# A change to a kernel

A Trainium2 kernel in Tile. Each change is traced through the code before it is run; then its result is given, and at the end why.

## The inputs

The reference program's inputs, by name, type and shape:

~~~text
L0_attn_x: float32 [8, 256, 128]
L0_attn_in_w: float32 [256, 128]
L0_attn_in_b: float32 [256]
L0_attn_conv_w: float32 [256, 1, 4]
L0_attn_conv_b: float32 [256]
L0_attn_xp_w: float32 [32, 256]
L0_attn_xp_b: float32 [32]
L0_attn_out_w: float32 [128, 16]
L0_attn_out_b: float32 [128]
L0_ffn_w1_w: float32 [512, 128]
L0_ffn_w1_s: float32 [512]
L0_ffn_w2_w: float32 [512, 128]
L0_ffn_w2_s: float32 [512]
L0_ffn_h1_w: float32 [512, 512]
L0_ffn_h1_s: float32 [512]
L0_ffn_h2_w: float32 [512, 512]
L0_ffn_h2_s: float32 [512]
L0_ffn_w3_w: float32 [128, 512]
L0_ffn_w3_s: float32 [128]
L1_attn_wq: float32 [128, 1024]
L1_attn_wk: float32 [128, 1024]
L1_attn_wv: float32 [128, 1024]
L1_attn_wo: float32 [1024, 128]
L1_attn_W1: float32 [16, 64, 64]
L1_attn_b1: float32 [16, 1, 64]
L1_attn_theta: float32 [16, 64, 1]
L1_attn_theta_bias: float32 [16, 1, 1]
L1_attn_alpha: float32 [64]
L1_attn_gamma: float32 [16, 1, 64]
L1_attn_beta: float32 [16, 1, 64]
L1_ffn_gate_w: float32 [8, 128]
L1_ffn_gate_b: float32 [8]
L1_ffn_w1: float32 [8, 128, 512]
L1_ffn_b1: float32 [8, 512]
L1_ffn_w2: float32 [8, 512, 128]
L1_ffn_b2: float32 [8, 128]
L1_ffn_sw1: float32 [128, 512]
L1_ffn_sb1: float32 [512]
L1_ffn_sw2: float32 [512, 128]
L1_ffn_sb2: float32 [128]
~~~

## The kernel

This version passes the check below.

~~~python
from contextlib import ExitStack
import numpy as np
import concourse.bacc as bacc
import concourse.bass as bass
import concourse.tile as tile
from concourse import mybir
from concourse._compat import with_exitstack
from concourse.bass_utils import run_bass_kernel_spmd
from concourse.masks import make_identity
F32 = mybir.dt.float32
AF = mybir.ActivationFunctionType
ALU = mybir.AluOpType
AX = mybir.AxisListType
P = 128
B, S, D = 8, 256, 128
NS = 16
DI = 256
FF = 512
H, HD, K = 16, 64, 64
HH = H // 2
NCH = S // K
NBP = B // 2
HC = H * HD
E = 8
NE = E + 1
TB = NBP * P
NT = NCH * NBP
NJ = 2 * B * S // P + E - 1
GJ = 3
NG = NJ // GJ
CAP = B * S
NXG = E * CAP + (NJ - 2 * B * S // P) * P
SLOTS = (0, 2, 3, 5, 1, 4)
EARLY, ROUTE = 8, 5
FFN = ((0, 8), (1, 8), (2, 8), (3, 8), (4, 2))
SHARED = ((5, 2), (13, 2), (14, 4), (15, 4), (16, 4))
ROUTED = ((6, 6), (7, 6), (8, 6), (9, 6), (10, 6), (11, 6), (12, 4))
FETCHES = ((13, 8), (14, 8), (15, 8), (16, 8))
C_EW2, C_EB1, C_EB2 = FF, 2 * FF, 2 * FF + 4
NEW = C_EB2 + D
I32 = mybir.dt.int32
C_INB, C_CW, C_CB = 0, 2, 10
C_W1S, C_W2S, C_H1S, C_H2S = 12, 16, 20, 24
C_ALPHA, C_INVK = 28, 29
NCOL = C_INVK + 1
R_XPB, R_OUTB, R_GB = 0, 32, 160
NRA = 184
R_B1, R_BE = 0, HC
R_G, R_TH = 0, HC
@with_exitstack
def tile_two_layers(ctx: ExitStack, tc: tile.TileContext, t: dict, out: bass.AP):
    nc = tc.nc
    const = ctx.enter_context(tc.tile_pool(name="const", bufs=1))
    small = ctx.enter_context(tc.tile_pool(name="small", bufs=2))
    ps1 = ctx.enter_context(tc.tile_pool(name="ps1", bufs=4, space=bass.MemoryType.PSUM))
    ps2 = ctx.enter_context(tc.tile_pool(name="ps2", bufs=2, space=bass.MemoryType.PSUM))
    side = {}
    side_ctx = ExitStack()
    side["ffn"] = side_ctx.enter_context(tc.tile_pool(name="ffn", bufs=1, side="right"))
    def bank(name):
        return ps1.tile([P, 512], F32, tag="bank", name=name)
    def two_banks(name):
        return ps2.tile([P, 2, 512], F32, tag="two", name=name)
    def resident(name, shape):
        return const.tile(shape, F32, tag=name, name=name)
    def resident_i(name, shape):
        return const.tile(shape, I32, tag=name, name=name)
    def load(name, shape, pool=const):
        sb = pool.tile(shape, F32, tag=name, name=name)
        nc.sync.dma_start(out=sb, in_=t[name])
        return sb
    ident = resident("ident", [P, P])
    make_identity(nc, ident)
    neg_half = resident("neg_half", [P, H])
    nc.gpsimd.memset(neg_half, -0.5)
    block_ones = resident("block_ones", [P, P])
    nc.gpsimd.memset(block_ones, 0.0)
    nc.gpsimd.memset(block_ones[0:64, 0:64], 1.0)
    nc.gpsimd.memset(block_ones[64:128, 64:128], 1.0)
    earlier = resident("earlier", [P, P])
    nc.gpsimd.memset(earlier, 1.0)
    nc.gpsimd.affine_select(
        out=earlier, in_=earlier, compare_op=ALU.is_gt, fill=0.0, base=0, pattern=[[1, P]],
        channel_multiplier=-1,
    )
    all_ones = resident("all_ones", [P, P])
    nc.gpsimd.memset(all_ones, 1.0)
    restart = resident("restart", [P, E, NBP])
    nc.gpsimd.memset(restart, 1.0)
    nc.gpsimd.memset(restart[:, :, 0:1], 0.0)
    rank = resident("rank", [P, E])
    room = resident("room", [P, E])
    free = resident("free", [P, E])
    for e in range(E):
        nc.gpsimd.memset(rank[:, e : e + 1], float(E - e))
        nc.gpsimd.memset(room[:, e : e + 1], float(e * CAP))
        nc.gpsimd.memset(free[:, e : e + 1], float(e * CAP))
    x1 = [resident(f"x1_{n}", [P, NBP, D]) for n in range(NCH)]
    xnT = [resident(f"xnT_{n}", [P, NBP, P]) for n in range(NCH)]
    xg_dram = tc.dram_tile([NXG, D], F32, name="xg_dram")
    yg_dram = tc.dram_tile([NJ * P, D], F32, name="yg_dram")
    turn = []
    def transfer(**what):
        ins = nc.gpsimd.indirect_dma_start(**what).ins
        tc.add_manual_dep(
            ins, turn[0].name,
            mybir.DependencyInfo(mybir.DependencyClass.NoSync, mybir.DependencyReason.DATA),
            reason="in turn",
        )
        return ins
    def rsqrt(dst, src, scale, eps, width):
        v = small.tile([P, H], F32, tag="rs_v", name="rs_v")
        nc.gpsimd.tensor_scalar(v[:, :width], src, scale, eps, ALU.mult, ALU.add)
        turn[:] = [nc.gpsimd.tensor_tensor(dst, v[:, :width], neg_half[:, :width], ALU.pow).ins]
    pending = []
    def later(f):
        pending.append(f)
    def flush():
        now, pending[:] = pending[:], []
        for f in now:
            f()
    def flush_all():
        while pending:
            flush()
    def ln_stats(src):
        st = small.tile([P, NBP, 6], F32, tag="ln_st", name="ln_st")
        mv = small.tile([P, NBP, 2], F32, tag="ln_mv", name="ln_mv")
        for i in range(NBP):
            nc.vector.bn_stats(st[:, i, :], src[:, i, :])
            nc.vector.bn_aggr(mv[:, i, :], st[:, i, :])
        rstd = small.tile([P, NBP], F32, tag="ln_r", name="ln_r")
        rsqrt(rstd, mv[:, :, 1], 1.0, 1e-5, NBP)
        return mv, rstd
    def ln_apply_T(src, stats, xn, dstT):
        mv, rstd = stats
        pt = bank("ln_pt").rearrange("p (i q) -> p i q", i=NBP)
        for i in range(NBP):
            nc.vector.tensor_scalar(
                xn[:, i, :], src[:, i, :], mv[:, i, 0:1], rstd[:, i : i + 1], ALU.subtract, ALU.mult
            )
            nc.tensor.transpose(pt[:, i, :], xn[:, i, :], ident)
        nc.scalar.copy(dstT, pt)
    ffn = side["ffn"]
    nc.sync.dma_start(out=x1[0], in_=t["x"][0])
    cols = load("cols", [P, NCOL])
    w1 = load("w1", [P, FF], ffn)
    w2 = load("w2", [P, FF], ffn)
    rows_a = resident("rows_a", [P, NRA])
    nc.sync.dma_start(out=rows_a, in_=t["rows_a"].partition_broadcast(P))
    slot = resident_i("slot", [P, NT, 2])
    slot_f = resident("slot_f", [P, NT, 2])
    wgt = resident("wgt", [P, NT, 2])
    eta = resident("eta", [P, NCH, NBP, H])
    te = resident("te", [P, 1])
    kc = resident("kc", [P, D])
    gw = resident("gw", [P, E + H])
    ready = []
    def scatter(tt, k, rows):
        ins = transfer(
            out=xg_dram,
            out_offset=bass.IndirectOffsetOnAxis(ap=slot[:, tt, k : k + 1], axis=0),
            in_=rows,
            in_offset=None,
        )
        tc.declare_no_dep(ins, group="scatter", reason="distinct rows")
        tc.add_to_no_dep_group("scatter", ins)
    def ffn_steps(n):
        s = {}
        def first(m):
            if m == 0:
                s["g"] = ffn.tile([P, 4, TB], F32, tag="g", name="g", bufs=2)
            ms = slice(m * P, (m + 1) * P)
            p1 = bank("p1")
            nc.tensor.matmul(p1, lhsT=w1[:, ms], rhs=xnT[n], start=True, stop=True)
            p2 = bank("p2")
            nc.tensor.matmul(p2, lhsT=w2[:, ms], rhs=xnT[n], start=True, stop=True)
            gs = ffn.tile([P, TB], F32, tag="gs", name="gs", bufs=2)
            nc.scalar.activation(gs, p1, AF.Silu, scale=cols[:, C_W1S + m : C_W1S + m + 1])
            later(
                lambda: nc.vector.scalar_tensor_tensor(
                    s["g"][:, m, :], p2, cols[:, C_W2S + m : C_W2S + m + 1], gs, ALU.mult, ALU.mult
                )
            )
        def hidden(w, c, src, dst, m):
            if m == 0:
                s[dst] = ffn.tile([P, 4, TB], F32, tag="g", name=dst, bufs=2)
            pm = bank("pm")
            for k in range(4):
                nc.tensor.matmul(
                    pm, lhsT=w[:, k, m * P : (m + 1) * P], rhs=s[src][:, k, :],
                    start=(k == 0), stop=(k == 3),
                )
            nc.scalar.activation(s[dst][:, m, :], pm, AF.Gelu, scale=cols[:, c + m : c + m + 1])
        def mix(half):
            if half == 0:
                s["po"] = bank("po0")
                nc.tensor.matmul(
                    s["po"], lhsT=ysp[:, n].rearrange("p x k -> p (x k)"),
                    rhs=out_w.rearrange("p b d -> p (b d)"), start=True, stop=False,
                )
            for bp in (2 * half, 2 * half + 1):
                for k in range(4):
                    nc.tensor.matmul(
                        s["po"][:, bp * D : (bp + 1) * D], lhsT=s["g2"][:, k, bp * P : (bp + 1) * P],
                        rhs=w3[:, k, :], start=False, stop=(bp == NBP - 1 and k == 3),
                    )
            if half == 1:
                later(residual)
        def residual():
            nc.vector.tensor_tensor(
                x1[n], x1[n], s["po"].rearrange("p (b d) -> p b d", b=NBP), ALU.add
            )
            s["stats"] = ln_stats(x1[n])
            later(norm)
        def norm():
            s["xn"] = const.tile([P, NBP, D], F32, tag="xn1", name="xn1")
            ln_apply_T(x1[n], s["stats"], s["xn"], xnT[n])
            nc.gpsimd.tensor_tensor(x1[n], x1[n], kc[:, None, :].to_broadcast([P, NBP, D]), ALU.add)
            later(gates)
        def gates():
            s["pg"] = bank("pg")[:, : NBP * (E + H)].rearrange("p (b c) -> p b c", b=NBP)
            for bp in range(NBP):
                nc.tensor.matmul(s["pg"][:, bp, :], lhsT=xnT[n][:, bp, :], rhs=gw, start=True, stop=True)
            later(scores)
        def scores():
            sg = small.tile([P, NBP, E + H], F32, tag="sg", name="sg")
            nc.vector.tensor_tensor(
                sg, s["pg"], rows_a[:, None, R_GB : R_GB + E + H].to_broadcast([P, NBP, E + H]), ALU.add
            )
            nc.scalar.activation(sg, sg, AF.Sigmoid)
            later(lambda: rates(sg))
        def rates(sg):
            nc.vector.tensor_scalar(eta[:, n], sg[:, :, E : E + H], te, None, ALU.mult)
            s["s"] = sg[:, :, 0:E]
            work = ffn.tile([P, 7, NBP * E], F32, tag="rt", name="rt")
            s["w"] = [work[:, i, :] for i in range(7)]
            choose(0)
            later(lambda: choose(1))
        def t_e(ap):
            return ap.rearrange("p (t e) -> p t e", e=E)
        def e_t(ap):
            return ap.rearrange("p (e t) -> p e t", e=E)
        mine = slice(n * NBP, (n + 1) * NBP)
        def choose(k):
            shape = [P, NBP, E]
            left = t_e(s["w"][2]) if k else s["s"]
            m = wgt[:, mine, k]
            nc.vector.tensor_reduce(m, left, AX.X, ALU.max)
            eq = t_e(s["w"][k])
            nc.vector.tensor_tensor(eq, left, m.unsqueeze(2).to_broadcast(shape), ALU.is_equal)
            nc.vector.tensor_tensor(eq, eq, rank[:, None, :].to_broadcast(shape), ALU.mult)
            mr = small.tile([P, NBP], F32, tag="tk_mr", name="tk_mr")
            nc.vector.tensor_reduce(mr, eq, AX.X, ALU.max)
            nc.vector.tensor_tensor(eq, eq, mr.unsqueeze(2).to_broadcast(shape), ALU.is_equal)
            if k == 0:
                nc.vector.scalar_tensor_tensor(t_e(s["w"][2]), eq, -4.0, s["s"], ALU.mult, ALU.add)
            else:
                sel = s["w"][3]
                nc.vector.tensor_tensor(sel, s["w"][0], s["w"][1], ALU.add)
                s["pn"] = bank("pn")[:, : 2 * NBP * E].rearrange("p (a c) -> p a c", a=2)
                nc.tensor.matmul(s["pn"][:, 0, :], lhsT=all_ones, rhs=sel, start=True, stop=True)
                nc.tensor.matmul(s["pn"][:, 1, :], lhsT=earlier, rhs=sel, start=True, stop=True)
                later(find_slots)
        def find_slots():
            cnt, upto = e_t(s["w"][4]), e_t(s["w"][5])
            nc.vector.tensor_copy(cnt, t_e(s["pn"][:, 0, :]).rearrange("p t e -> p e t"))
            nc.vector.tensor_tensor_scan(
                s["w"][5], restart.rearrange("p e t -> p (e t)"), s["w"][4], 0.0, ALU.mult, ALU.add
            )
            nc.vector.tensor_tensor(cnt, upto, cnt, ALU.subtract)
            nc.vector.tensor_tensor(cnt, cnt, free.unsqueeze(2).to_broadcast([P, E, NBP]), ALU.add)
            nc.vector.tensor_tensor(free, free, upto[:, :, NBP - 1], ALU.add)
            at = t_e(s["w"][6])
            nc.vector.tensor_tensor(at, cnt.rearrange("p e t -> p t e"), t_e(s["pn"][:, 1, :]), ALU.add)
            for k in range(2):
                best = t_e(s["w"][k])
                nc.vector.tensor_tensor(best, best, at, ALU.mult)
                nc.vector.tensor_reduce(slot_f[:, mine, k], best, AX.X, ALU.add)
            nc.vector.tensor_copy(slot[:, mine, :], slot_f[:, mine, :])
            for bp in range(NBP):
                for k in range(2):
                    ready.append(lambda bp=bp, k=k: scatter(n * NBP + bp, k, s["xn"][:, bp, :]))
        return (
            [lambda m=m: first(m) for m in range(4)]
            + [lambda m=m: hidden(h1w, C_H1S, "g", "g1", m) for m in range(4)]
            + [lambda m=m: hidden(h2w, C_H2S, "g1", "g2", m) for m in range(4)]
            + [lambda half=half: mix(half) for half in range(2)]
        )
    with tc.tile_pool(name="l0", bufs=1) as l0, tc.tile_pool(name="l0b", bufs=2) as l0b:
        for n in range(1, NCH):
            nc.sync.dma_start(out=x1[n], in_=t["x"][n])
        in_w = load("in_w", [P, DI], l0)
        h1w = load("h1", [P, 4, FF], ffn)
        xp_w = l0.tile([P, 2, 2 * NS + 1], F32, tag="xp_w", name="xp_w")
        nc.gpsimd.memset(xp_w[:, :, 2 * NS : 2 * NS + 1], 1.0)
        nc.sync.dma_start(out=xp_w[:, :, 0 : 2 * NS], in_=t["xp_w"])
        h2w = load("h2", [P, 4, FF], ffn)
        nc.sync.dma_start(out=gw[:, 0:E], in_=t["gate_w"])
        wk = load("wk", [P, HC])
        rows_g = l0.tile([P, 2 * HC], F32, tag="rows_g", name="rows_g")
        nc.sync.dma_start(out=rows_g, in_=t["rows_g"].partition_broadcast(P))
        w3 = load("w3", [P, 4, D], ffn)
        w3s = l0.tile([P, D], F32, tag="w3s", name="w3s")
        nc.sync.dma_start(out=w3s, in_=t["w3s"].partition_broadcast(P))
        out_w = ffn.tile([P, NBP, D], F32, tag="out_w", name="out_w")
        nc.gpsimd.memset(out_w, 0.0)
        for par in range(2):
            for bp in range(NBP):
                r = par * 64 + bp * NS
                nc.sync.dma_start(out=out_w[r : r + NS, bp, :], in_=t["out_w"])
        wv = load("wv", [P, HC])
        rows_b = resident("rows_b", [P, 2 * HC])
        nc.sync.dma_start(out=rows_b, in_=t["rows_b"].partition_broadcast(P))
        W0 = load("W1", [P, HH, HD])
        wo = load("wo", [P, HH, D])
        wqT = load("wqT", [P, HH, D], l0)
        headT = load("headT", [P, 2, HH], l0)
        shared_w = resident("shared_w", [P, NEW])
        nc.sync.dma_start(out=shared_w, in_=t["moe_w"][E * P : NE * P, :])
        wq = load("wq", [P, HC])
        zeros = l0.tile([P, D], F32, tag="zeros", name="zeros")
        nc.gpsimd.memset(zeros, 0.0)
        nc.sync.dma_start(
            out=xg_dram.rearrange("(j p) d -> p j d", p=P),
            in_=zeros[:, None, :].to_broadcast([P, NXG // P, D]),
        )
        def layernorm0(n):
            xn = l0b.tile([P, NBP, D], F32, tag="ln_xn", name="ln_xn")
            ln_apply_T(x1[n], ln_stats(x1[n]), xn, xnT[n])
            nc.gpsimd.tensor_tensor(
                x1[n], x1[n], rows_a[:, None, R_OUTB : R_OUTB + D].to_broadcast([P, NBP, D]), ALU.add
            )
        layernorm0(0)
        steps = ffn_steps(0)
        for step in steps[:4]:
            step()
            flush()
        for n in range(1, NCH):
            layernorm0(n)
        hs = []
        for half in range(2):
            hp = l0b.tile([P, B, S + 3], F32, tag="hp", name="hp")
            nc.gpsimd.memset(hp[:, :, 0:3], 0.0)
            for n in range(NCH):
                ph = bank("ph")
                nc.tensor.matmul(
                    ph, lhsT=in_w[:, half * P : (half + 1) * P], rhs=xnT[n], start=True, stop=True
                )
                nc.scalar.activation(
                    hp[:, :, 3 + n * K : 3 + (n + 1) * K],
                    ph.rearrange("p (b k) -> p b k", b=B),
                    AF.Identity,
                    bias=cols[:, C_INB + half : C_INB + half + 1],
                )
            hc = l0.tile([P, B, S], F32, tag=f"hc_{half}", name=f"hc_{half}")
            cw = C_CW + 4 * half
            nc.vector.tensor_scalar(
                hc, hp[:, :, 3 : 3 + S], cols[:, cw + 3 : cw + 4],
                cols[:, C_CB + half : C_CB + half + 1], ALU.mult, ALU.add,
            )
            for j in range(3):
                nc.vector.scalar_tensor_tensor(
                    hc, hp[:, :, j : j + S], cols[:, cw + j : cw + j + 1], hc, ALU.mult, ALU.add
                )
            nc.scalar.activation(hc, hc, AF.Silu)
            hs.append(hc)
        nc.vector.tensor_tensor(
            w3, w3, w3s[:, None, :].to_broadcast([P, 4, D]), ALU.mult
        )
        for step in steps[4:12]:
            step()
        pab = bank("pab").rearrange("p (a j q) -> p a j q", a=2, j=2)
        abT = l0.tile([P, 2, 2, P], F32, tag="abT", name="abT")
        for j in range(2):
            pxp = bank("pxp")[:, : B * (2 * NS + 1)].rearrange("p (b c) -> p b c", b=B)
            for b in range(B):
                for half in range(2):
                    nc.tensor.matmul(
                        pxp[:, b, :], lhsT=hs[half][:, b, j * P : (j + 1) * P], rhs=xp_w[:, half, :],
                        start=(half == 0), stop=(half == 1),
                    )
            xp = l0b.tile([P, B, 2 * NS], F32, tag="xp", name="xp")
            nc.vector.tensor_tensor(
                xp, pxp[:, :, 0 : 2 * NS],
                rows_a[:, None, R_XPB : R_XPB + 2 * NS].to_broadcast([P, B, 2 * NS]), ALU.add,
            )
            ab = l0b.tile([P, 2, 2, NBP, NS], F32, tag="ab", name="ab")
            by_parity = "p (bp par) s -> p par bp s"
            ea = l0b.tile([P, B, NS], F32, tag="ea", name="ea")
            nc.scalar.activation(ea, xp[:, :, 0:NS], AF.Exp)
            nc.scalar.activation(ab[:, 0], ea.rearrange(by_parity, par=2), AF.Exp, scale=-1.0)
            nc.scalar.activation(ea, xp[:, :, NS : 2 * NS], AF.Silu)
            nc.vector.tensor_tensor(
                ea, ea, pxp[:, :, 2 * NS : 2 * NS + 1].to_broadcast([P, B, NS]), ALU.mult
            )
            nc.vector.tensor_copy(ab[:, 1], ea.rearrange(by_parity, par=2))
            for a in range(2):
                nc.tensor.transpose(pab[:, a, j, :], ab[:, a].rearrange("p x y s -> p (x y s)"), ident)
        nc.scalar.copy(abT, pab)
        ys = l0.tile([P, S], F32, tag="ys", name="ys")
        nc.vector.tensor_tensor_scan(
            ys, abT[:, 0].rearrange("p j q -> p (j q)"), abT[:, 1].rearrange("p j q -> p (j q)"),
            0.0, ALU.mult, ALU.add,
        )
        ysp = ffn.tile([P, NCH, 2, K], F32, tag="ysp", name="ysp")
        nc.gpsimd.memset(ysp, 0.0)
        for par in range(2):
            r = slice(par * 64, par * 64 + 64)
            nc.vector.tensor_copy(ysp[r, :, par, :], ys[r, :].rearrange("p (n k) -> p n k", n=NCH))
        th = rows_g[:, R_TH : R_TH + HC]
        nc.vector.tensor_tensor(th, th, wk, ALU.mult)
        nc.vector.tensor_reduce(
            gw[:, E : E + H], th.rearrange("p (h d) -> p h d", h=H), AX.X, ALU.add
        )
        nc.vector.tensor_scalar(
            te, cols[:, C_INVK : C_INVK + 1], cols[:, C_ALPHA : C_ALPHA + 1], 0.0, ALU.add, ALU.max
        )
        nc.vector.tensor_scalar(te, te, 1.0 / HD, None, ALU.mult)
        gam = rows_g[:, R_G : R_G + HC].rearrange("p (h d) -> p h d", h=H)
        beta = rows_b[:, R_BE : R_BE + HC].rearrange("p (h d) -> p h d", h=H)
        gam2 = resident("gam2", [P, H, HD])
        nc.gpsimd.tensor_tensor(wv, wv, wk, ALU.subtract)
        nc.gpsimd.tensor_tensor(wv, wv, rows_g[:, R_G : R_G + HC], ALU.mult)
        nc.gpsimd.tensor_tensor(gam2, gam, gam, ALU.mult)
        nc.gpsimd.tensor_tensor(beta, beta, gam, ALU.mult)
        B0 = rows_b[:, R_B1 : R_B1 + HC].rearrange("p (h d) -> p h d", h=H)
        for src, groups in ((W0, HH), (B0, H)):
            m = small.tile([P, H], F32, tag="cmean", name="cmean")[:, :groups]
            nc.vector.tensor_reduce(m, src, AX.X, ALU.add)
            nc.vector.tensor_scalar(m, m, 1.0 / HD, None, ALU.mult)
            nc.vector.tensor_tensor(
                src, src, m.unsqueeze(2).to_broadcast([P, groups, HD]), ALU.subtract
            )
        pf = bank("pf")
        for hp in range(HH):
            nc.tensor.matmul(
                pf[:, 0:D], lhsT=wqT[:, hp, :], rhs=wo[:, hp, :], start=(hp == 0), stop=(hp == HH - 1)
            )
        wqo = resident("wqo", [P, D])
        nc.scalar.copy(wqo, pf[:, 0:D])
        bpad = l0.tile([P, HH, P], F32, tag="bpad", name="bpad")
        nc.gpsimd.tensor_copy(bpad, headT[:, 1, :].unsqueeze(2).to_broadcast([P, HH, P]))
        pf2 = bank("pf2")[:, 0:D]
        for hp in range(HH):
            nc.tensor.matmul(
                pf2, lhsT=bpad[:, hp, :], rhs=wo[:, hp, :], start=(hp == 0), stop=(hp == HH - 1)
            )
        nc.vector.scalar_tensor_tensor(kc, shared_w[:, C_EB2:NEW], 0.1, pf2, ALU.mult, ALU.add)
        nc.vector.tensor_tensor(
            wo, wo, headT[:, 0, :].unsqueeze(2).to_broadcast([P, HH, D]), ALU.mult
        )
        for step in steps[12:]:
            step()
        ffn1 = ffn_steps(1)
        flush()
        for step in ffn1[:EARLY]:
            step()
            flush()
        flush_all()
    l1 = ctx.enter_context(tc.tile_pool(name="l1", bufs=1, reuse_waits="tile"))
    l1b = ctx.enter_context(tc.tile_pool(name="l1b", bufs=2, reuse_waits="tile"))
    def open_moe():
        side_ctx.close()
        side["moe"] = ctx.enter_context(tc.tile_pool(name="moe", bufs=2, side="right", reuse_waits="tile"))
    wrow = resident_i("wrow", [P, NJ])
    xrow = resident_i("xrow", [P, NJ])
    yslot = resident_i("yslot", [P, NT, 2])
    def routing_steps():
        r = {}
        def work(name):
            return side["moe"].tile([P, NEW], F32, tag="ew", name=name, bufs=4)
        def constants():
            open_moe()
            r["w"], r["v"] = work("rt_w"), work("rt_v")
            w = r["w"]
            ints = w[:, 0:NJ].bitcast(I32)
            nc.gpsimd.iota(ints, [[1, NJ]], base=0, channel_multiplier=0)
            r["count"] = w[:, NJ : 2 * NJ]
            nc.gpsimd.tensor_copy(r["count"], ints)
            r["count128"] = w[:, 2 * NJ : 2 * NJ + NT]
            nc.gpsimd.tensor_scalar(r["count128"], r["count"][:, 0:NT], float(P), None, ALU.mult)
            r["tiles"] = w[:, 100 : 100 + E]
            r["last"] = w[:, 110 : 110 + E]
            r["row"] = w[:, 120 : 120 + NJ]
            r["first"] = w[:, 160 : 160 + NJ]
            r["past"] = w[:, 200 : 200 + NJ * E].rearrange("p (j e) -> p j e", e=E)
            r["full"] = w[:, 520 : 520 + E * NT].rearrange("p (e t) -> p e t", e=E)
        def tiles():
            n_tiles, last, past = r["tiles"], r["last"], r["past"]
            nc.vector.tensor_tensor(last, free, room, ALU.subtract)
            nc.vector.tensor_tensor(
                r["full"], last.unsqueeze(2).to_broadcast([P, E, NT]),
                r["count128"][:, None, :].to_broadcast([P, E, NT]), ALU.is_gt,
            )
            nc.vector.tensor_reduce(n_tiles, r["full"], AX.X, ALU.add)
            nc.vector.tensor_tensor_scan(last, all_ones[:, 0:E], n_tiles, 0.0, ALU.mult, ALU.add)
            nc.vector.tensor_tensor(
                past, last[:, None, :].to_broadcast([P, NJ, E]),
                r["count"][:, :, None].to_broadcast([P, NJ, E]), ALU.is_le,
            )
            row = r["row"]
            nc.vector.tensor_reduce(row, past, AX.X, ALU.add)
            nc.vector.tensor_scalar(row, row, float(P), None, ALU.mult)
            nc.vector.tensor_copy(wrow, row)
        def rows():
            past, first, row = r["past"], r["first"], r["row"]
            nc.vector.tensor_tensor(
                past, past, r["tiles"][:, None, :].to_broadcast([P, NJ, E]), ALU.mult
            )
            nc.vector.tensor_reduce(first, past, AX.X, ALU.add)
            nc.vector.tensor_tensor(first, r["count"], first, ALU.subtract)
            nc.vector.tensor_scalar(first, first, float(P), None, ALU.mult)
            nc.vector.scalar_tensor_tensor(first, row, float(CAP // P), first, ALU.mult, ALU.add)
            nc.vector.tensor_copy(xrow, first)
        def results():
            step = r["last"][:, 0 : E - 1]
            nc.vector.tensor_scalar(step, r["tiles"][:, 0 : E - 1], float(P), -float(CAP), ALU.mult, ALU.add)
            shape = [P, NT * 2, E - 1]
            over = r["v"][:, 0 : NT * 2 * (E - 1)].rearrange("p (c e) -> p c e", e=E - 1)
            flat = slot_f.rearrange("p t k -> p (t k)")
            nc.vector.tensor_tensor(
                over, flat.unsqueeze(2).to_broadcast(shape),
                room[:, None, 1:E].to_broadcast(shape), ALU.is_ge,
            )
            nc.vector.tensor_tensor(over, over, step[:, None, :].to_broadcast(shape), ALU.mult)
            sums = r["v"][:, 1000 : 1000 + NT * 2]
            nc.vector.tensor_reduce(sums, over, AX.X, ALU.add)
            nc.vector.tensor_tensor(sums, flat, sums, ALU.add)
            nc.vector.tensor_copy(yslot.rearrange("p t k -> p (t k)"), sums)
        def weights():
            tot = small.tile([P, NT], F32, tag="tk_tot", name="tk_tot")
            nc.vector.tensor_tensor(tot, wgt[:, :, 0], wgt[:, :, 1], ALU.add)
            nc.vector.tensor_scalar(tot, tot, 1e-6, None, ALU.add)
            nc.vector.reciprocal(tot, tot)
            nc.vector.tensor_tensor(wgt, wgt, tot.unsqueeze(2).to_broadcast([P, NT, 2]), ALU.mult)
        return [constants, tiles, rows, results, weights]
    def shared_steps(n, half):
        held = {}
        pairs = slice(2 * half, 2 * half + 2)
        def first():
            held["hid"] = side["moe"].tile([P, 4, 2 * P], F32, tag="hid", name="hid", bufs=1)
            for i in range(2):
                pm = bank("pm1").rearrange("p (m q) -> p m q", m=2)
                for j in range(2):
                    m = 2 * i + j
                    nc.tensor.matmul(
                        pm[:, j, :], lhsT=shared_w[:, m * P : (m + 1) * P], rhs=xnT[n][:, pairs, :],
                        start=True, stop=True,
                    )
                for j in range(2):
                    m = 2 * i + j
                    nc.scalar.activation(
                        held["hid"][:, m, :], pm[:, j, :], AF.Gelu,
                        bias=shared_w[:, C_EB1 + m : C_EB1 + m + 1],
                    )
        def second():
            py = bank("py")[:, : 2 * D]
            for i in range(2):
                for m in range(4):
                    nc.tensor.matmul(
                        py[:, i * D : (i + 1) * D], lhsT=held["hid"][:, m, i * P : (i + 1) * P],
                        rhs=shared_w[:, C_EW2 + m * D : C_EW2 + (m + 1) * D],
                        start=(m == 0), stop=(m == 3),
                    )
            x = x1[n][:, pairs, :]
            nc.vector.scalar_tensor_tensor(
                x, py.rearrange("p (b d) -> p b d", b=2), 0.1, x, ALU.mult, ALU.add
            )
        return [first, second]
    ew, xg, xgT, hidden, ysum, unsummed = {}, {}, {}, {}, {}, []
    def expert_weights(j):
        if j < NJ:
            w = side["moe"].tile([P, NEW], F32, tag="ew", name=f"ew_{j}", bufs=4)
            r = nc.sync.value_load(wrow[0:1, j : j + 1], min_val=0, max_val=E * P)
            nc.sync.dma_start(out=w, in_=t["moe_w"][bass.ds(r, P), :])
            ew[j] = w
    def routed_tokens(g):
        if g < NG:
            xg[g] = side["moe"].tile([P, GJ, D], F32, tag="xg", name="xg")
            for i in range(GJ):
                j = g * GJ + i
                r = nc.sync.value_load(xrow[0:1, j : j + 1], min_val=0, max_val=NXG - P)
                nc.sync.dma_start(out=xg[g][:, i, :], in_=xg_dram[bass.ds(r, P), :])
    def routed_tokens_T(g):
        if g < NG:
            pt = bank("pxg")[:, : GJ * P].rearrange("p (j q) -> p j q", j=GJ)
            src = xg.pop(g)
            for j in range(GJ):
                nc.tensor.transpose(pt[:, j, :], src[:, j, :], ident)
            xgT[g] = side["moe"].tile([P, GJ, P], F32, tag="xgT", name="xgT")
            nc.vector.tensor_copy(xgT[g], pt)
    def routed_first(j):
        w = ew[j]
        ph = bank("phd")
        hid = side["moe"].tile([P, 4, P], F32, tag="rhid", name="rhid")
        for m in range(4):
            ms = slice(m * P, (m + 1) * P)
            nc.tensor.matmul(
                ph[:, ms], lhsT=w[:, ms], rhs=xgT[j // GJ][:, j % GJ, :], start=True, stop=True
            )
        for m in range(4):
            ms = slice(m * P, (m + 1) * P)
            nc.scalar.activation(
                hid[:, m, :], ph[:, ms], AF.Gelu, bias=w[:, C_EB1 + m : C_EB1 + m + 1]
            )
        hidden[j] = hid
    def routed_second(j):
        w = ew[j]
        hid = hidden.pop(j)
        py = bank("pyr")[:, :D]
        for m in range(4):
            nc.tensor.matmul(
                py, lhsT=hid[:, m, :], rhs=w[:, C_EW2 + m * D : C_EW2 + (m + 1) * D],
                start=(m == 0), stop=(m == 3),
            )
        unsummed.append((j, py))
    def routed_sums():
        for j, py in unsummed:
            g, i = divmod(j, GJ)
            if i == 0:
                ysum[g] = side["moe"].tile([P, GJ, D], F32, tag="ys", name="ys")
            nc.vector.tensor_tensor(ysum[g][:, i, :], py, ew.pop(j)[:, C_EB2:NEW], ALU.add)
            if i == GJ - 1:
                nc.sync.dma_start(
                    out=yg_dram[g * GJ * P : (g + 1) * GJ * P, :].rearrange("(j p) d -> p j d", p=P),
                    in_=ysum.pop(g),
                )
        unsummed.clear()
    def routed_step(j):
        if j == 0:
            expert_weights(0)
            expert_weights(1)
            expert_weights(2)
            routed_tokens(0)
            routed_tokens_T(0)
            routed_first(0)
        routed_sums()
        expert_weights(j + 3)
        if j % GJ == 0:
            routed_tokens(j // GJ + 1)
        if j % GJ == 1:
            routed_tokens_T(j // GJ + 1)
        if j + 1 < NJ:
            routed_first(j + 1)
        if j < NJ:
            routed_second(j)
    fetched = []
    def fetch(tt, k):
        y = side["moe"].tile([P, D], F32, tag="yc", name="yc", bufs=6)
        transfer(
            out=y, out_offset=None, in_=yg_dram,
            in_offset=bass.IndirectOffsetOnAxis(ap=yslot[:, tt, k : k + 1], axis=0),
        )
        fetched.append((tt, k, y))
    def add_fetched(keep):
        while len(fetched) > keep:
            tt, k, y = fetched.pop(0)
            n, bp = divmod(tt, NBP)
            nc.vector.scalar_tensor_tensor(
                x1[n][:, bp, :], y, wgt[:, tt, k : k + 1], x1[n][:, bp, :], ALU.mult, ALU.add
            )
    Wst = [l1.tile([P, 2, HH, HD], F32, tag=f"W_{bp}", name=f"W_{bp}") for bp in range(NBP)]
    Bst = [l1.tile([P, H, HD], F32, tag=f"B_{bp}", name=f"B_{bp}") for bp in range(NBP)]
    def heads(ap):
        return ap.rearrange("p (h d) -> p h d", h=H)
    def full(ap):
        return ap.rearrange("p a b -> p (a b)")
    def project(xT, w, name):
        pp = two_banks(name)
        for j in range(2):
            nc.tensor.matmul(pp[:, j, :], lhsT=xT, rhs=w[:, j * 512 : (j + 1) * 512], start=True, stop=True)
        return heads(full(pp))
    def transpose_pairs(src, name, bufs=2):
        pt = full(two_banks(f"p{name}")).rearrange("p (h q) -> p h q", h=HH)
        for hp in range(HH):
            nc.tensor.transpose(
                pt[:, hp, :], src[:, 2 * hp : 2 * hp + 2, :].rearrange("p a c -> p (a c)"), ident
            )
        dst = l1b.tile([P, HH, P], F32, tag=name, name=name, bufs=bufs)
        nc.scalar.copy(dst, pt)
        return dst
    queries = {}
    def query_pairs(c, h0):
        if c not in queries:
            queries[c] = l1b.tile([P, HH, 2 * P], F32, tag="xqT", name="xqT")
        n, half = divmod(c, 2)
        pq = full(two_banks("pq")).rearrange("p (h q) -> p h q", q=2 * P)
        for i in range(HH // 2):
            nc.tensor.matmul(
                pq[:, i, :], lhsT=wq[:, (h0 + i) * P : (h0 + i + 1) * P],
                rhs=xnT[n][:, 2 * half : 2 * half + 2, :], start=True, stop=True,
            )
        nc.scalar.copy(queries[c][:, h0 : h0 + HH // 2, :], pq)
    def apply_W(xT, t0, W, name):
        pz = two_banks(name)
        z4 = pz.rearrange("p a (h d) -> p a h d", h=HH)
        for hp in range(HH):
            for b in range(2):
                for a in range(2):
                    ra, rb = slice(a * 64, a * 64 + 64), slice(b * 64, b * 64 + 64)
                    nc.tensor.matmul(
                        z4[rb, a, hp, :], lhsT=xT[ra, hp, t0 + b * 64 : t0 + b * 64 + 64],
                        rhs=W[ra, hp, :] if W is W0 else W[ra, b, hp, :], start=True, stop=True,
                    )
        return z4
    def add_bias(dst, z4, bias):
        by_pair = "p (h a) d -> p h a d"
        nc.vector.tensor_tensor(
            dst.rearrange(by_pair, a=2), z4.rearrange("p a h d -> p h a d"),
            bias.rearrange(by_pair, a=2), ALU.add,
        )
    def per_head(ap):
        return ap.unsqueeze(2).to_broadcast([P, H, HD])
    def square(z):
        sq = l1b.tile([P, H, HD], F32, tag="scr", name="sq")
        nc.scalar.activation(sq, z, AF.Square)
        return sq
    def inverse_std(sq):
        v = small.tile([P, H], F32, tag="var", name="var")
        nc.vector.tensor_reduce(v, sq, AX.X, ALU.add)
        r = small.tile([P, H], F32, tag="rstd", name="rstd")
        rsqrt(r, v, 1.0 / HD, 1e-6, H)
        return r
    class Unit:
        def __init__(self, u):
            self.u = u
            self.n, self.bp = divmod(u, NBP)
        def old(self):
            return (W0, B0) if self.n == 0 else (Wst[self.bp], Bst[self.bp])
        def keys(self):
            self.xk = l1b.tile([P, H, HD], F32, tag="xk", name="xk", bufs=3)
            nc.scalar.copy(self.xk, project(xnT[self.n][:, self.bp, :], wk, "pk"))
        def keys_T(self):
            self.xkT = transpose_pairs(self.xk, "xkT", bufs=1)
        def queries(self):
            query_pairs(self.u // 2, HH // 2 * (self.u % 2))
        def target(self):
            self.t = l1b.tile([P, H, HD], F32, tag="u", name="u", bufs=1)
            nc.vector.tensor_tensor(
                self.t, beta, project(xnT[self.n][:, self.bp, :], wv, "pv"), ALU.subtract
            )
        def apply_keys(self):
            self.z4 = apply_W(self.xkT, 0, self.old()[0], "pz")
        def states(self):
            self.xh = l1b.tile([P, H, HD], F32, tag="xh", name="xh")
            add_bias(self.xh, self.z4, self.old()[1])
            self.sq = square(self.xh)
        def states_std(self):
            self.r = inverse_std(self.sq)
        def normalise(self):
            nc.vector.tensor_tensor(self.xh, self.xh, per_head(self.r), ALU.mult)
            self.er = small.tile([P, H], F32, tag="er", name="er")
            nc.vector.tensor_tensor(self.er, self.r, eta[:, self.n, self.bp, :], ALU.mult)
            self.g = l1b.tile([P, H, HD], F32, tag="gx", name="gx")
            nc.gpsimd.tensor_tensor(self.g, self.xh, gam2, ALU.mult)
            turn[:] = [nc.gpsimd.tensor_tensor(self.g, self.g, self.t, ALU.add).ins]
        def means(self):
            self.s1 = small.tile([P, H], F32, tag="s1", name="s1")
            nc.vector.tensor_reduce(self.s1, self.g, AX.X, ALU.add)
            scr = l1b.tile([P, H, HD], F32, tag="scr", name="scr")
            nc.vector.tensor_tensor(scr, self.g, self.xh, ALU.mult)
            self.s2 = small.tile([P, H], F32, tag="s2", name="s2")
            nc.vector.tensor_reduce(self.s2, scr, AX.X, ALU.add)
            nc.vector.tensor_scalar(self.s1, self.s1, 1.0 / HD, None, ALU.mult)
            nc.vector.tensor_scalar(self.s2, self.s2, 1.0 / HD, None, ALU.mult)
        def gradient(self):
            nc.vector.tensor_tensor(self.xh, self.xh, per_head(self.s2), ALU.mult)
            nc.vector.tensor_tensor(self.g, self.g, self.xh, ALU.subtract)
            nc.vector.tensor_tensor(self.g, self.g, per_head(self.s1), ALU.subtract)
            nc.vector.tensor_tensor(self.g, self.g, per_head(self.er), ALU.mult)
        def steps_of_W(self):
            g = self.g
            self.pw = two_banks("pw")
            w4 = self.pw.rearrange("p b (h d) -> p b h d", h=HH)
            for hp in range(HH):
                for a in range(2):
                    for b in range(2):
                        ra, rb = slice(a * 64, a * 64 + 64), slice(b * 64, b * 64 + 64)
                        nc.tensor.matmul(
                            w4[ra, b, hp, :], lhsT=self.xk[rb, 2 * hp + a, :], rhs=g[rb, 2 * hp + a, :],
                            start=True, stop=True,
                        )
            self.w4 = w4
            self.pb = two_banks("pb")
            for j in range(2):
                nc.tensor.matmul(
                    self.pb[:, j, :], lhsT=block_ones, rhs=full(g[:, j * HH : (j + 1) * HH, :]),
                    start=True, stop=True,
                )
        def update(self):
            W, b = self.old()
            if self.n == 0:
                W = W0[:, None].to_broadcast([P, 2, HH, HD])
            nc.vector.tensor_tensor(Wst[self.bp], W, self.w4, ALU.subtract)
            nc.vector.tensor_tensor(Bst[self.bp], b, heads(full(self.pb)), ALU.subtract)
        def apply_queries(self):
            self.z4 = apply_W(queries[self.u // 2], self.u % 2 * P, Wst[self.bp], "pzq")
        def outputs(self):
            self.o = l1b.tile([P, H, HD], F32, tag="o", name="o", bufs=1)
            add_bias(self.o, self.z4, Bst[self.bp])
            self.sq = square(self.o)
        def outputs_std(self):
            self.r = inverse_std(self.sq)
        def normalise_outputs(self):
            nc.vector.tensor_tensor(self.o, self.o, per_head(self.r), ALU.mult)
        def outputs_T(self):
            self.oT = transpose_pairs(self.o, "oT", bufs=1)
        def mix_heads(self):
            self.po = bank("po1")[:, :D]
            for hp in range(HH):
                nc.tensor.matmul(
                    self.po, lhsT=self.oT[:, hp, :], rhs=wo[:, hp, :], start=(hp == 0), stop=False
                )
            nc.tensor.matmul(
                self.po, lhsT=xnT[self.n][:, self.bp, :], rhs=wqo, start=False, stop=True
            )
        def residual(self):
            x = x1[self.n][:, self.bp, :]
            nc.vector.tensor_tensor(x, x, self.po, ALU.add)
    units = NCH * NBP
    fill = {u: [] for u in range(units + 2)}
    moves = {u: [] for u in range(units + 2)}
    steps = ffn1[EARLY:] + ffn_steps(2) + ffn_steps(3)
    for turn_u, k in FFN:
        fill[turn_u] += [steps.pop(0) for _ in range(k)]
    route = routing_steps()
    fill[ROUTE] += [route.pop(0)]
    shared = [step for n in range(NCH) for half in range(2) for step in shared_steps(n, half)]
    for turn_u, k in SHARED:
        fill[turn_u] += [shared.pop(0) for _ in range(k)]
    fill[ROUTE] += route
    routed = [lambda j=j: routed_step(j) for j in range(NJ + 1)]
    for turn_u, k in ROUTED:
        fill[turn_u] += [routed.pop(0) for _ in range(k)]
    fetches = [lambda tt=tt, k=k: fetch(tt, k) for tt in range(NT) for k in range(2)]
    for turn_u, k in FETCHES:
        moves[turn_u] += [fetches.pop(0) for _ in range(k)]
    ctx.enter_context(tc.manual_schedule(engines={mybir.EngineType.DVE}))
    live = {0: Unit(0)}
    live[0].keys()
    live[0].keys_T()
    live[0].queries()
    live[0].apply_keys()
    for u in range(units + 2):
        new = Unit(u + 1) if u + 1 < units else None
        if new:
            live[u + 1] = new
        z, g, o = live.get(u), live.get(u - 1), live.pop(u - 2, None)
        todo = fill[u]
        ready += moves[u]
        def transfers(k):
            add_fetched(3)
            for _ in range(min(k, len(ready))):
                ready.pop(0)()
        slots = [0] * len(SLOTS)
        for k in range(len(todo)):
            slots[SLOTS[k % len(SLOTS)]] += 1
        def filler():
            flush()
            for _ in range(slots.pop(0)):
                flush()
                todo.pop(0)()
        if z:
            z.states()
        if new:
            new.keys()
        if g:
            g.means()
        filler()
        if new:
            new.keys_T()
        if z:
            z.states_std()
        transfers(3)
        if z:
            z.target()
        if o:
            o.normalise_outputs()
        filler()
        if new:
            new.queries()
        if o:
            o.outputs_T()
        if g:
            g.gradient()
        filler()
        if o:
            o.mix_heads()
        if z:
            z.normalise()
        transfers(3)
        if g:
            g.steps_of_W()
        if o:
            o.residual()
        filler()
        if g:
            g.update()
            g.apply_queries()
        filler()
        if new:
            new.apply_keys()
        if g:
            g.outputs()
        filler()
        if g:
            g.outputs_std()
        transfers(2)
    while ready:
        transfers(3)
    add_fetched(0)
    for n in range(NCH):
        nc.sync.dma_start(out=out[n], in_=x1[n])
def _f(a):
    return np.ascontiguousarray(np.asarray(a))
def _by_tile(x):
    return _f(x.reshape(NBP, 2, NCH, K, D).transpose(2, 1, 3, 0, 4).reshape(NCH, P, NBP, D))
def _chunks(v):
    return v.reshape(-1, P).T
def _layouts(i):
    i = {k: np.asarray(v) for k, v in i.items()}
    a, f, q, m = "L0_attn_", "L0_ffn_", "L1_attn_", "L1_ffn_"
    conv_w = i[a + "conv_w"].reshape(2, P, 4).transpose(1, 0, 2).reshape(P, 8)
    inv_k = (np.float32(1) / np.arange(1, K + 1, dtype=np.float32)).astype(np.float32)
    cols = np.concatenate(
        [
            _chunks(i[a + "in_b"]), conv_w, _chunks(i[a + "conv_b"]),
            _chunks(i[f + "w1_s"]), _chunks(i[f + "w2_s"]), _chunks(i[f + "h1_s"]), _chunks(i[f + "h2_s"]),
            np.tile(i[q + "alpha"], 2)[:, None], np.tile(inv_k, 2)[:, None],
        ],
        axis=1,
    )
    rows_a = np.concatenate(
        [i[a + "xp_b"], i[a + "out_b"], i[m + "gate_b"], i[q + "theta_bias"].reshape(-1)]
    )
    rows_b = np.concatenate([i[q + k].reshape(-1) for k in ("b1", "beta")])
    rows_g = np.concatenate([i[q + k].reshape(-1) for k in ("gamma", "theta")])
    def k_major(w):
        return w.reshape(-1, P, w.shape[-1]).transpose(1, 0, 2)
    w1 = np.concatenate([i[m + "w1"], i[m + "sw1"][None]])
    w2 = np.concatenate([i[m + "w2"], i[m + "sw2"][None]])
    b1 = np.concatenate([i[m + "b1"], i[m + "sb1"][None]])
    b2 = np.concatenate([i[m + "b2"], i[m + "sb2"][None]])
    moe_w = np.concatenate(
        [
            w1, w2.reshape(NE, 4, P, D).transpose(0, 2, 1, 3).reshape(NE, P, FF),
            b1.reshape(NE, 4, P).transpose(0, 2, 1), np.broadcast_to(b2[:, None, :], (NE, P, D)),
        ],
        axis=2,
    ).reshape(NE * P, NEW)
    laid = {
        "x": _by_tile(i[a + "x"]),
        "in_w": i[a + "in_w"].T,
        "cols": cols,
        "rows_a": rows_a,
        "w3s": i[f + "w3_s"],
        "rows_b": rows_b,
        "rows_g": rows_g,
        "xp_w": k_major(i[a + "xp_w"].T),
        "out_w": i[a + "out_w"].T,
        "w1": i[f + "w1_w"].T,
        "w2": i[f + "w2_w"].T,
        "h1": k_major(i[f + "h1_w"].T),
        "h2": k_major(i[f + "h2_w"].T),
        "w3": k_major(i[f + "w3_w"].T),
        "wq": i[q + "wq"],
        "wk": i[q + "wk"],
        "wv": i[q + "wv"],
        "wo": i[q + "wo"].reshape(HH, P, D).transpose(1, 0, 2),
        "wqT": k_major(i[q + "wq"].T),
        "headT": np.stack([i[q + k].reshape(HH, P).T for k in ("gamma", "beta")], axis=1),
        "W1": i[q + "W1"].reshape(HH, P, HD).transpose(1, 0, 2),
        "gate_w": i[m + "gate_w"].T,
        "moe_w": moe_w,
    }
    return {k: _f(v) for k, v in laid.items()}
def kernel(**inputs):
    arrays = _layouts(inputs)
    nc = bacc.Bacc("TRN2", target_bir_lowering=False, num_devices=1)
    t = {
        k: nc.dram_tensor(f"in_{k}", v.shape, mybir.dt.from_np(v.dtype), kind="ExternalInput").ap()
        for k, v in arrays.items()
    }
    out = nc.dram_tensor("out", (NCH, P, NBP, D), F32, kind="ExternalOutput").ap()
    with tile.TileContext(nc) as tc:
        tile_two_layers(tc, t, out)
    r = run_bass_kernel_spmd(nc, [{f"in_{k}": v for k, v in arrays.items()}], core_ids=[0])
    y = r.results[0]["out"]
    return _f(y.reshape(NCH, 2, K, NBP, D).transpose(3, 1, 0, 2, 4).reshape(B, S, D))
~~~

## The check

Each version is built for the chip and then run in the instruction-level simulator with its race detector on. The run must end, and the outputs must be finite and agree with the reference within bounds. A version can fail by a data race, a semaphore race, a deadlock, NaN or inf, wrong values, a read of memory that it has not written, or a refusal by the build. The simulator fills memory that was never written with NaN and refuses most reads of bytes that still belong to an earlier tile. Tile gives a tile its slot at its first write; tiles of one tag take their slots in the order in which the code first writes them, while other ready work may be reordered; a deadlock over slots is found when the kernel is built. The race detector takes semaphore waits and drains, with what follows from them, as order. Queue order serves between TensorE's matmuls and transposes, except in the row-tile case below; on another engine it does not order a compute instruction's write after an earlier compute instruction's read, whatever the distance. It also counts as data races, when nothing orders them, two engines on one PSUM bank and 32-partition quadrant, reads included; two matmuls from different row tiles of one tiling mode into one bank and quadrant; and two Pool instructions in which different Q7 cores both read or both write the same 16 partitions, the cores being counted from each operand's start partition. A wait on an engine's compute instruction covers its earlier compute instructions. Most reads of SBUF or PSUM bytes last written under another tensor's name are refused, padding included.

## Change 1, to the kernel above

~~~diff
--- before.py
+++ after.py
@@ -33,8 +33,8 @@
 SLOTS = (0, 2, 3, 5, 1, 4)
 EARLY, ROUTE = 8, 5
 FFN = ((0, 8), (1, 8), (2, 8), (3, 8), (4, 2))
-SHARED = ((5, 2), (13, 2), (14, 4), (15, 4), (16, 4))
-ROUTED = ((6, 6), (7, 6), (8, 6), (9, 6), (10, 6), (11, 6), (12, 4))
+SHARED = ((4, 4), (5, 4), (14, 2), (15, 4), (16, 2))
+ROUTED = ((6, 4), (7, 6), (8, 6), (9, 6), (10, 6), (11, 6), (12, 6))
 FETCHES = ((13, 8), (14, 8), (15, 8), (16, 8))
 C_EW2, C_EB1, C_EB2 = FF, 2 * FF, 2 * FF + 4
 NEW = C_EB2 + D
@@ -232,7 +232,7 @@
         def rates(sg):
             nc.vector.tensor_scalar(eta[:, n], sg[:, :, E : E + H], te, None, ALU.mult)
             s["s"] = sg[:, :, 0:E]
-            work = ffn.tile([P, 7, NBP * E], F32, tag="rt", name="rt")
+            work = const.tile([P, 7, NBP * E], F32, tag="rt", name="rt")
             s["w"] = [work[:, i, :] for i in range(7)]
             choose(0)
             later(lambda: choose(1))
@@ -470,7 +470,6 @@
         def work(name):
             return side["moe"].tile([P, NEW], F32, tag="ew", name=name, bufs=4)
         def constants():
-            open_moe()
             r["w"], r["v"] = work("rt_w"), work("rt_v")
             w = r["w"]
             ints = w[:, 0:NJ].bitcast(I32)
@@ -527,6 +526,7 @@
             nc.vector.tensor_reduce(sums, over, AX.X, ALU.add)
             nc.vector.tensor_tensor(sums, flat, sums, ALU.add)
             nc.vector.tensor_copy(yslot.rearrange("p t k -> p (t k)"), sums)
+            load_first_tiles()
         def weights():
             tot = small.tile([P, NT], F32, tag="tk_tot", name="tk_tot")
             nc.vector.tensor_tensor(tot, wgt[:, :, 0], wgt[:, :, 1], ALU.add)
@@ -567,7 +567,7 @@
                 x, py.rearrange("p (b d) -> p b d", b=2), 0.1, x, ALU.mult, ALU.add
             )
         return [first, second]
-    ew, xg, xgT, hidden, ysum, unsummed = {}, {}, {}, {}, {}, []
+    ew, xg, xgT, hidden, ysum, unsummed, unstored = {}, {}, {}, {}, {}, [], []
     def expert_weights(j):
         if j < NJ:
             w = side["moe"].tile([P, NEW], F32, tag="ew", name=f"ew_{j}", bufs=4)
@@ -576,7 +576,7 @@
             ew[j] = w
     def routed_tokens(g):
         if g < NG:
-            xg[g] = side["moe"].tile([P, GJ, D], F32, tag="xg", name="xg")
+            xg[g] = side["moe"].tile([P, GJ, D], F32, tag="xg", name="xg", bufs=3)
             for i in range(GJ):
                 j = g * GJ + i
                 r = nc.sync.value_load(xrow[0:1, j : j + 1], min_val=0, max_val=NXG - P)
@@ -621,29 +621,37 @@
                 ysum[g] = side["moe"].tile([P, GJ, D], F32, tag="ys", name="ys")
             nc.vector.tensor_tensor(ysum[g][:, i, :], py, ew.pop(j)[:, C_EB2:NEW], ALU.add)
             if i == GJ - 1:
-                nc.sync.dma_start(
-                    out=yg_dram[g * GJ * P : (g + 1) * GJ * P, :].rearrange("(j p) d -> p j d", p=P),
-                    in_=ysum.pop(g),
-                )
+                unstored.append(g)
         unsummed.clear()
+    def store_results():
+        while unstored:
+            g = unstored.pop()
+            nc.sync.dma_start(
+                out=yg_dram[g * GJ * P : (g + 1) * GJ * P, :].rearrange("(j p) d -> p j d", p=P),
+                in_=ysum.pop(g),
+            )
+    def load_first_tiles():
+        routed_tokens(0)
+        for j in range(3):
+            expert_weights(j)
+        routed_tokens(1)
     def routed_step(j):
         if j == 0:
-            expert_weights(0)
-            expert_weights(1)
-            expert_weights(2)
-            routed_tokens(0)
             routed_tokens_T(0)
             routed_first(0)
+        if j % GJ == 0:
+            routed_tokens(j // GJ + 2)
+        store_results()
         routed_sums()
         expert_weights(j + 3)
-        if j % GJ == 0:
-            routed_tokens(j // GJ + 1)
         if j % GJ == 1:
             routed_tokens_T(j // GJ + 1)
         if j + 1 < NJ:
             routed_first(j + 1)
         if j < NJ:
             routed_second(j)
+        if j == NJ:
+            store_results()
     fetched = []
     def fetch(tt, k):
         y = side["moe"].tile([P, D], F32, tag="yc", name="yc", bufs=6)
@@ -823,8 +831,8 @@
     steps = ffn1[EARLY:] + ffn_steps(2) + ffn_steps(3)
     for turn_u, k in FFN:
         fill[turn_u] += [steps.pop(0) for _ in range(k)]
+    fill[ROUTE - 1] += [open_moe]
     route = routing_steps()
-    fill[ROUTE] += [route.pop(0)]
     shared = [step for n in range(NCH) for half in range(2) for step in shared_steps(n, half)]
     for turn_u, k in SHARED:
         fill[turn_u] += [shared.pop(0) for _ in range(k)]
~~~

### Trace

1. Hunks in order.
 - `SHARED`, `ROUTED`: unit turns of the shared and routed steps.
 - `rates`: tile "rt" `[P, 7, 36]` moves from pool `ffn` to `const`.
 - `constants`: loses `open_moe()`.
 - `results`: ends with `load_first_tiles()`.
 - New list `unstored`; tag "xg" goes from 2 to 3 bufs.
 - `routed_sums` defers the `yg_dram` store to `store_results`.
 - `routed_step`: first loads are gone; `routed_tokens(j // GJ + 2)` precedes the sums; a last store comes at `j == NJ`.
 - `fill[ROUTE - 1] += [open_moe]`; `constants` now follows the shared steps of unit 5.

2. Counts. The FFN list is 6 + 14 + 14 = 34, and 8+8+8+8+2 = 34. SHARED is 4+4+2+4+2 = 16, and 4·2·2 steps exist. ROUTED is 4 + 6·6 = 40 = NJ + 1 with NJ = 39. No step is dropped or popped from an empty list.

3. Space. With "rt" at 1008 B (1024 padded), `const` is about 61024 B, `small` 2176, `l1` 32768 and `l1b` 69632: 165600 on the left. `ffn` without "rt" is w1, w2 4096 + g 16384 + gs 4096 + h1, h2 16384 + w3, out_w, ysp 6144 = 47104. The total is 212704 against about 208 KiB. Before the change it was 164576 + 48128, the same 212704, so the move is neutral. `moe` is ew 18560 + hid 4096 + rhid 4096 + xg 4608 + xgT, ys, yc 9216 = 40576, below 47104. During `l0` (38240 + 25792 = 64032, less than l1 + l1b) the extra 1 KiB fits.

4. Does `open_moe` close `ffn` while something still needs it? Unit 4 has seven items: `mix(0)`, `mix(1)`, `open_moe` and four shared. The slots are [2,1,1,1,1,1]. Filler 0 pops both mixes, leaving `residual` pending. Filler 1 flushes `residual`, then `norm`, then runs `open_moe`. Filler 2 runs `gates`, `scores`, shared first. Filler 3 runs `rates` with `choose(0)`, then `choose(1)`, shared second. Filler 4 runs `find_slots`. After the close only `rates` would have asked `ffn` for a tile, and it now asks `const`. `w1`, `h1w`, `w3`, `out_w`, `ysp` and `g2` have their last reads in the mixes or earlier. Shared steps in filler 2 find `side["moe"]` present.

5. "rt" has one slot in `const`. Each `rates(n)` comes after `find_slots(n-1)` in code: n=1 finishes in unit 1 filler 0, n=2 in unit 2 filler 5, n=3 starts `rates` in unit 4 filler 3. No tile of this tag is written while an unissued reader of the previous one remains.

6. Could `load_first_tiles` read `xg_dram` before every scatter is issued in code? That would give zeros for some tokens. Scatters of n=2 enter `ready` in unit 2 filler 5: 2 go at that unit's end and 6 in unit 3, so the list is empty. The eight of n=3 enter in unit 4 filler 4. `transfers(2)` at the end of unit 4 issues 2; unit 5 issues 3 after filler 0 and 3 after filler 2, making 8.
 Unit 5 has nine items, slots [2,1,2,2,1,1]: shared ×2; shared; shared and `constants`; `tiles` and `rows`; `results`; `weights`. `results` runs in filler 4, after the eighth scatter. The margin is exact, and it holds: the reads follow all 32 scatters, so Tile gives them the dependency.

7. Inputs of those loads. `wrow` is written in `tiles`, `xrow` in `rows`, both in filler 3. `tiles` reads `free`, whose last update is in unit 4 filler 4. `results` reads `slot_f`, complete at the same point. The DRAM zero fill precedes the scatters. These are all ordinary tracked reads.

8. "xn1" has one slot. `norm(3)` in unit 4 filler 1 overwrites it; its earlier readers, the n=2 scatters included, were all issued by the end of unit 3. The scatters of n=3 depend on `turn[0]`, an earlier Pool instruction that does not need the new loads. No cycle.

9. "ew" slots, four. First writes in order: rt_w (`constants`), rt_v (`over`), ew_0, ew_1, ew_2. ew_2 takes rt_w's slot; rt_w's last use is `step`, read in `results` before the call. `weights` uses only `wgt` and `tot`. ew_3 at step 0 takes rt_v's slot. At step j, ew_{j+3} takes that of ew_{j-1}, whose last reader is the sum just above. Step 39 asks for 42, guarded.

10. "xg" slots, three. Groups 0 and 1 load in unit 5, group 2 at j=0. At j=3, group 3 needs group 0's slot, transposed at j=0. At j=18, group 8 needs group 5's slot, transposed at j=13. At j=33 group 13 fails `g < NG` (13). Group g+1 is transposed at j=3g+1, after its load. `routed_first(0)` in unit 6 finds `xgT[0]` and `ew[0]`.

11. Stores. The sum of j=2 occurs at step 3 and appends g=0; step 4 stores it before `routed_sums` allocates the next "ys" tile. The final sum (38) happens at step 39, where `j == NJ` stores g=12. Each `ysum` is popped once. Step 39 is the last item of unit 12; fetches enter `ready` in unit 13, so every `yg_dram` row is written in code before a fetch. `yslot` dates from unit 5.

12. PSUM tag "bank", four slots, with DVE order fixed. The worst new mix is unit 4 filler 3: `pn` stays open while `py` is allocated and consumed; `find_slots` then reads `pn`. In filler 2, `pg` is read by `scores` before the two `pm1` tiles. `po1` opens after filler 2 and closes before filler 3. At most two stay open when another is requested, so no slot cycle. Shared matmuls keep start/stop groups sequential within a bank, as the Trainium skill's PSUM page requires.

13. Shared steps in units 4 and 5 read `xnT[0]`, `xnT[1]` (not rewritten after `norm`) and add into `x1` on DVE, beside `Unit.residual` on the same engine. Addition order alone changes, which is rounding. "hid" with one slot is filled and consumed by adjacent steps.

14. Weighing. No fault was found. The riskiest access is the early read of `xg_dram` from `results`; it closes through `transfers(3)` after filler 2 of unit 5, which issues the last scatter. The second is closing `ffn` early, closed by `const.tile` in `rates`. The forecast is a pass, with residual doubt over the tight SBUF total and scheduler slot behaviour.

Verdict before the run: it passes the check (chance of passing: 87 in 100).

### Result

The version passed the check. It also gave the right result on a Trainium2 chip.

## Why change 1 passed

A near version deadlocked:

~~~text
DeadlockException: Deadlock detected!
Tile pk_2434 (needed by I-2435, InstMatmult from kernel.py::680) is waiting for a slot of tag 'two' of pool 'ps2' (bufs=2); all of that tag's slots are held by pz_2375, pzq_2336.
Tile rt_v_2072 (needed by I-2370, InstTensorTensor from kernel.py::522) is waiting for a slot of tag 'ew' of pool 'moe' (bufs=4); all of that tag's slots are held by ew_0_2270, ew_1_2281, ew_2_2292, rt_w_2071.
If the tiles on a line above must be live at the same time, raise bufs= for their tag or give some of them another tag.
  line 994, in kernel: with tile.TileContext(nc) as tc:
~~~

From that version to this one:

~~~diff
--- before.py
+++ after.py
@@ -34,6 +34,6 @@
 EARLY, ROUTE = 8, 5
 FFN = ((0, 8), (1, 8), (2, 8), (3, 8), (4, 2))
-SHARED = ((5, 2), (13, 2), (14, 4), (15, 4), (16, 4))
-ROUTED = ((6, 6), (7, 6), (8, 6), (9, 6), (10, 6), (11, 6), (12, 4))
+SHARED = ((4, 4), (5, 4), (14, 2), (15, 4), (16, 2))
+ROUTED = ((6, 4), (7, 6), (8, 6), (9, 6), (10, 6), (11, 6), (12, 6))
 FETCHES = ((13, 8), (14, 8), (15, 8), (16, 8))
 C_EW2, C_EB1, C_EB2 = FF, 2 * FF, 2 * FF + 4
@@ -233,5 +233,5 @@
             nc.vector.tensor_scalar(eta[:, n], sg[:, :, E : E + H], te, None, ALU.mult)
             s["s"] = sg[:, :, 0:E]
-            work = ffn.tile([P, 7, NBP * E], F32, tag="rt", name="rt")
+            work = const.tile([P, 7, NBP * E], F32, tag="rt", name="rt")
             s["w"] = [work[:, i, :] for i in range(7)]
             choose(0)
@@ -471,5 +471,4 @@
             return side["moe"].tile([P, NEW], F32, tag="ew", name=name, bufs=4)
         def constants():
-            open_moe()
             r["w"], r["v"] = work("rt_w"), work("rt_v")
             w = r["w"]
@@ -513,5 +512,4 @@
             nc.vector.scalar_tensor_tensor(first, row, float(CAP // P), first, ALU.mult, ALU.add)
             nc.vector.tensor_copy(xrow, first)
-            load_first_tiles()
         def results():
             step = r["last"][:, 0 : E - 1]
@@ -529,4 +527,5 @@
             nc.vector.tensor_tensor(sums, flat, sums, ALU.add)
             nc.vector.tensor_copy(yslot.rearrange("p t k -> p (t k)"), sums)
+            load_first_tiles()
         def weights():
             tot = small.tile([P, NT], F32, tag="tk_tot", name="tk_tot")
@@ -833,6 +832,6 @@
     for turn_u, k in FFN:
         fill[turn_u] += [steps.pop(0) for _ in range(k)]
+    fill[ROUTE - 1] += [open_moe]
     route = routing_steps()
-    fill[ROUTE] += [route.pop(0)]
     shared = [step for n in range(NCH) for half in range(2) for step in shared_steps(n, half)]
     for turn_u, k in SHARED:
~~~

The easiest place to break was tag `"ew"` in `moe`, `bufs=4`, which `rt_w`, `rt_v` and the expert weights share. Slots go at first write. `rt_w` is written in `constants`, but `rt_v` only by the `ALU.is_ge` into `over` in `results`. Here `load_first_tiles()` is the last line of `results`, so the order is `rt_w`, `rt_v`, `ew_0`, `ew_1`, `ew_2`. The last one needs `rt_w` released, and its last reader, the multiply by `step`, already stands above the call.

The near version called it at the end of `rows`. Then `rt_w`, `ew_0`, `ew_1` and `ew_2` took all four slots, exactly the holders that the message lists, and `rt_v_2072` waited at I-2370. `rt_w` is freed only by the `step` multiply, which itself needs `over`. The `ew` tiles are freed only by sums in `routed_sums`, later in the DVE order that `manual_schedule` fixes. That is a cycle.

The `ps2` line is likely a consequence: the DVE reads of `pzq_2336` and `pz_2375` in `add_bias` queue behind I-2370, so `pk_2434` gets no slot. The deciding rule, slots at first write in code order, is stated with the check; the message shows its effect. That `transfers(3)` issues the last scatter before the loads is a separate closure, which the near run does not test.

The trace in hindsight. The forecast was right. Step 9 decided it: it puts `rt_v` at `over`, ahead of `ew_0`, and ends `rt_w` at `step`, "read in `results` before the call". Step 14 ranks the `xg_dram` read as riskiest and leaves out the `ew` order where the near version broke, though step 9 had closed it. Steps 1 and 3 misstate the size of `rt`: `NBP * E` is 4 · 8 = 32, not 36, so the tile is `[P, 7, 32]` and takes 896 B, not 1008 B padded to 1024. `const` is then 60896 B and the left side 165472 B. The total is 212576 B both before and after the change, not 212704, and it still fits in about 208 KiB, so the conclusion that the move is neutral stands. Recounted and matching: unit 4 slots [2,1,1,1,1,1], unit 5 slots [2,1,2,2,1,1], eight scatters as 2 + 3 + 3, `moe` at 40576 bytes. The result settles the doubts left over the SBUF total and the scheduler's slot behaviour. No step rested on left-out lines.

To carry over. When prefetches move earlier and share a tag with scratch tiles, list the tag's first writes in code order: a scratch tile first written after the prefetches can find every slot held, one of them by a tile whose last reader needs that scratch.
